# A change to a kernel

A Trainium2 kernel in raw Bass. Each change is traced through the code before it is run; then its result is given, and at the end why.

## The inputs

From the reference program:

~~~python
kernel_name = 'mk_recurrent_d2_jaxref_r4_4890a3'
~~~

The reference program's inputs, by name, type and shape:

~~~text
L0_attn_x: float32 [4, 1024, 512]
L0_attn_Wqkv: float32 [512, 1536]
L0_attn_bqkv: float32 [1536]
L0_attn_Wout: float32 [512, 512]
L0_attn_bout: float32 [512]
L0_attn_slopes: float32 [16]
L0_ffn_w_fc: float32 [2048, 512]
L0_ffn_w_proj: float32 [512, 2048]
L1_attn_wq: float32 [512, 512]
L1_attn_wk: float32 [512, 512]
L1_attn_wv: float32 [512, 512]
L1_attn_wo: float32 [512, 512]
L1_ffn_wq_gate: int32 [1408, 512]
L1_ffn_s_gate: float32 [1408]
L1_ffn_wq_up: int32 [1408, 512]
L1_ffn_s_up: float32 [1408]
L1_ffn_wq_down: int32 [512, 1408]
L1_ffn_s_down: float32 [512]
~~~

## The kernel

This version passes the check below. Parts that the changes do not touch are left out, as marked.

~~~python
import concourse.bass as bass
from concourse import mybir
from contextlib import ExitStack
F32 = mybir.dt.float32
F32R = mybir.dt.float32r
I32 = mybir.dt.int32
BF16 = mybir.dt.bfloat16
ALU = mybir.AluOpType
ACT = mybir.ActivationFunctionType
AX = mybir.AxisListType
P = 128
BATCH, SEQ, DIM, HEADS = 4, 1024, 512, 16
# ... lines 13 to 15 left out
CPB = SEQ // P
KD = DIM // P
HPG = P // HD
# ... lines 19 to 23 left out
def need(eng, sem, count):
    if isinstance(count, int) and count <= 0:
        return
    eng.wait_ge(sem, count)
def live(c, n):
    return not isinstance(c, int) or 0 <= c < n
def ticks(eng, first, loop_from, loop_to, last, tick):
    for t in range(first, loop_from):
# ... lines 32 to 46 left out
def two_pass(pe, out, a_hi, a_lo, w, ks, first, last):
    for k in ks:
        for n, a in enumerate((a_hi, a_lo)):
            mm = pe.matmul(out, a(k), w(k), start=(first and k == ks[0] and n == 0),
                           stop=(last and k == ks[-1] and n == 1))
    return mm
def cap(count, most):
    return min(count, most) if isinstance(count, int) else count
def layer0_attention(nc, x, Wqkv, bqkv, Wout, bout, slopes, s_out, w_fcT, w_projT, sums_out, stage, gamma_w):
# ... lines 56 to 59 left out
    with ExitStack() as ctx:
        sb = lambda name, shape, dt=F32: ctx.enter_context(nc.sbuf_tensor(f"l0_attn_{name}", shape, dt))
        sem = lambda name: ctx.enter_context(nc.semaphore(f"l0_attn_{name}"))
# ... lines 63 to 100 left out
        ps = lambda name, shape: ctx.enter_context(nc.psum_tensor(f"l0_attn_{name}", shape, F32))
# ... lines 102 to 134 left out
        def pieces_of(t, first, per_tick):
            return [n for n in range(per_tick * (t - first), per_tick * (t - first + 1)) if 0 <= n < 2 * PIECES]
# ... lines 137 to 245 left out
        def _(act):
# ... lines 247 to 253 left out
            def split(k):
                act.wait_ge(raw_in[k], 16)
                act.activation(wq_hi[:, k, :], raw_q[:, k, :], ACT.Copy).then_inc(w_hi_made, 1)
# ... lines 257 to 265 left out
            def tick(t, p):
                if t == -1:
                    split(0)
                    split(1)
                if t == 0:
                    split(2)
                    split(3)
# ... lines 273 to 307 left out
        def _(dve):
            def split(k):
                dve.wait_ge(w_hi_made, k + 1)
                dve.tensor_tensor(wq_lo[:, k, :], raw_q[:, k, :], fp32(wq_hi[:, k, :]), ALU.subtract).then_inc(w_lo_made, 1)
# ... lines 312 to 318 left out
            def tick(t, p):
                if isinstance(t, int) and t == -1:
                    split(0)
                    split(1)
                if isinstance(t, int) and t == 0:
                    split(2)
                    split(3)
                    dve.wait_ge(bias_in, 32)
                if isinstance(t, int) and t == 1:
# ... lines 328 to 331 left out
                if isinstance(t, int) and t == 0:
# ... lines 333 to 379 left out
                if live(c, CHUNKS):
                    need(dve, upd_done, c + 1)
                    kp = keep[:, bass.ds(c, 1)] if not isinstance(c, int) else keep[:, c:c + 1]
# ... lines 383 to 397 left out
        def _(pe):
            def turn(bank, src, done):
# ... lines 400 to 407 left out
            def tick(t, p):
                q = (p + 1) % 2
                if isinstance(t, int) and t == -1:
                    pe.wait_ge(made, 4)
                if isinstance(t, int) and t == 0:
                    pe.wait_ge(w_lo_made, KD)
                if isinstance(t, int) and t == 2:
# ... lines 415 to 421 left out
                if live(c, CHUNKS):
                    need(pe, masked_ready, HPG * (c - 1) + HPG)
                    need(pe, qkv_ready, 3 * c + 1)
                    turn(ps_qt, qkv[q][:, 0:DIM], qt_turned)
                    need(pe, qkv_ready, 3 * c + 2)
                    turn(ps_kt, qkv[q][:, DIM:2 * DIM], kt_turned)
# ... lines 428 to 431 left out
                if live(c, CHUNKS):
                    need(pe, s_ready, t - 2)
                    need(pe, xn_ready, c + 1)
                    turn(ps_x, xn[q], x_turned)
# ... lines 436 to 480 left out
def layer0_ffn(nc, x, s_in, stage, gamma_w, x1_out, xt_out, wqkvT, x_tiles, w_tile):
# ... lines 482 to 486 left out
    with ExitStack() as ctx:
        sb = lambda name, shape, dt=F32: ctx.enter_context(nc.sbuf_tensor(f"l0_ffn_{name}", shape, dt))
        sem = lambda name: ctx.enter_context(nc.semaphore(f"l0_ffn_{name}"))
# ... lines 490 to 502 left out
        small = lambda first, count: [w_tile[:, KD * FC + DIM * (first + i):KD * FC + DIM * (first + i + 1)].rearrange("p (k n) -> p k n", k=KD) for i in range(count)]
# ... lines 504 to 519 left out
        ps = lambda name, shape: ctx.enter_context(nc.psum_tensor(f"l0_ffn_{name}", shape, F32))
# ... lines 521 to 546 left out
        def _(sp):
# ... lines 548 to 556 left out
            def tick(t, p):
                if isinstance(t, int) and t == CHUNKS:
# ... lines 559 to 583 left out
        def _(pool):
# ... lines 585 to 597 left out
            def tick(t, p):
                if isinstance(t, int) and t == -1:
# ... lines 600 to 638 left out
        def _(act):
# ... lines 640 to 649 left out
            def tick(t, p):
# ... lines 651 to 663 left out
                for n in range(NF):
                    if live(t, CHUNKS):
# ... lines 666 to 670 left out
                        if isinstance(t, int) and t == 0 and n < 2:
# ... lines 672 to 682 left out
                if live(t, CHUNKS):
                    need(act, quant_h, G_N * t + G_SUM)
                    need(act, h_turned, NF * (t - 1))
                    if isinstance(t, int) and t == 0:
# ... lines 687 to 691 left out
                if isinstance(t, int) and t == CHUNKS + 1:
# ... lines 693 to 696 left out
        def _(dve):
# ... lines 698 to 704 left out
            def tick(t, p):
# ... lines 706 to 786 left out
                if isinstance(t, int) and t == CHUNKS + 1:
# ... lines 788 to 791 left out
        def _(pe):
            def turn(bank, src, done):
# ... lines 794 to 796 left out
            def tick(t, p):
                if isinstance(t, int) and t == -1:
                    pe.wait_ge(made, CONSTANTS)
                if isinstance(t, int) and t == 0:
                    pe.wait_ge(fc_expanded, KD)
                if isinstance(t, int) and t == 2:
                    pe.wait_ge(proj_expanded, KD)
                for n in range(NF):
# ... lines 805 to 811 left out
                    if live(c, CHUNKS):
                        need(pe, quant_h, G_N * c + G_CODES)
                        need(pe, ht_lo_ready, NF * c + n - 1)
                        turn(ps_turn[n % 2], hc[p][:, DIM * n:DIM * n + DIM], h_turned)
                c = t + 1
                if live(c, CHUNKS):
                    need(pe, ln_b, B_N * c + B_CODES)
                    need(pe, xt1_lo_ready, t - 3)
                    turn(ps_turn_x, codes[1 - p], c_turned)
# ... lines 821 to 829 left out
                if live(c, CHUNKS):
# ... lines 831 to 833 left out
                    turn(ps_turn_x, xn1[1 - p], f_turned)
            ticks(pe, *sched, tick)
def layer1_attention(nc, xt_in, wqkvT, rope_cos, rope_sin, yt_out, den_out, woT, gateT, upT, x_tiles, w_tile, wo_hi, wo_lo, stage):
    NT = BATCH * GROUPS
    G3 = 3 * P
    QB = SEQ // DIM
    STEPS = QB * CPB
    RING = 4
    XTS = 4
    PAIR = HPG // 2
    TURNS = CPB // 2
    SUMS = 2
    PER_SUM = CPB // SUMS
    ADDS = HPG // PAIR * (CPB - SUMS)
    R = HD // 2
    with ExitStack() as ctx:
        sb = lambda name, shape, dt=F32: ctx.enter_context(nc.sbuf_tensor(f"l1_attn_{name}", shape, dt))
        sem = lambda name: ctx.enter_context(nc.semaphore(f"l1_attn_{name}"))
        w_hi, w_lo = (w_tile[:, KD * 3 * DIM * i:KD * 3 * DIM * (i + 1)].rearrange("p (g k n) -> p k g n", k=KD, g=GROUPS) for i in range(2))
        cos_t, sin_t = sb("cos_t", [P, CPB, R]), sb("sin_t", [P, CPB, R])
        ident, ones = sb("ident", [P, P]), sb("ones", [P, HD])
        pick_max = sb("pick_max", [P, P], F32R)
        two = lambda name, shape, dt=F32: [sb(f"{name}{i}", shape, dt) for i in range(2)]
        minus_max = sb("minus_max", [P, CPB, P])
        xt = [x_tiles[:, i, :, :, :] for i in range(XTS)]
        x_tok = [sb(f"x_tok{i}", [P, 2, P]) for i in range(4)]
        swapped = sb("swapped", [P, 2 * HPG, R])
        qk_hi, qk_lo = ([w[:, :, :].rearrange("p (a c) n -> p a (c n)", a=2), sb(f"qk_{n}", [P, 2, SEQ], F32R)] for n, w in (("hi", wo_hi), ("lo", wo_lo)))
        ffn_raw = two("ffn_raw", [P, HID], I32)
        max_t = two("max_t", [P, DIM], F32R)
        v = two("v", [P, CPB, P])
        maxima = two("maxima", [P, CPB, HPG, 2])
        probs = [stage[:, HPG * DIM * i:HPG * DIM * (i + 1)].rearrange("p (h n) -> p h n", h=HPG) for i in range(RING)]
        summed = [[sb(f"summed{qb}_{i}", [P, HPG, DIM]) for i in range(SUMS)] for qb in range(QB)]
        y_sb, den_sb = two("y_sb", [P, DIM]), two("den_sb", [P, DIM])
        ps = lambda name, shape: ctx.enter_context(nc.psum_tensor(f"l1_attn_{name}", shape, F32))
        ps_sc = ps("ps_sc", [P, HPG, DIM])
        ps_max = ps("ps_max", [P, PAIR, DIM])
        ps_prep = ps("ps_prep", [P, 4, P])
        ps_y = ps("ps_y", [P, DIM])
        xt_ld = [sem(f"xt_ld{i}") for i in range(XTS)]
        y_den_stored = [sem(f"y_den_stored{i}") for i in range(QB)]
        proj_done, rope_step, proj_read = sem("proj_done"), sem("rope_step"), sem("proj_read")
        qk_turned, hi_ready, lo_ready = sem("qk_turned"), sem("hi_ready"), sem("lo_ready")
        max_done, max_read, max_ready = sem("max_done"), sem("max_read"), sem("max_ready")
        max_turned, max_t_ready = sem("max_turned"), sem("max_t_ready")
        score_done, exp_done, pv_done, added = sem("score_done"), sem("exp_done"), sem("pv_done"), sem("added")
        den_done, den_read, y_copied = sem("den_done"), sem("den_read"), sem("y_copied")
        later_in = sem("later_in")
        made, tabs_in, w_hi_made, others_made = sem("made"), sem("tabs_in"), sem("w_hi_made"), sem("others_made")
        CONSTANTS = 5 + HPG
        added_late, raw_ld, ffn_made, wo_hi_made = sem("added_late"), [sem(f"raw_ld{i}") for i in range(2)], sem("ffn_made"), sem("wo_hi_made")
        block = ctx.enter_context(nc.Block())
        def raw(g):
            tile = (summed[1][0], summed[1][1], summed[0][1])[g - 1]
            return tile[:, :, :].rearrange("p h n -> p (h n)")[:, 0:KD * G3].rearrange("p (k n) -> p k n", k=KD)
        EVENTS = {0: ("turn", 1, 3), 2: ("den", 2, 0), 4: ("turn", 0, 0), 6: ("max", 1, 0),
# ... lines 891 to 897 stand in the diff
            while True:
                t, s = (t, s - 1) if s else (t - 1, STEPS - 1)
                if isinstance(t, int) and t < 0:
                    return None
                e = event(t, s)
                if e:
                    kind, m, i = e
                    return {"proj": (proj_read, CPB * m + i + 1), "turn": (lo_ready, TURNS * m + i + 1),
                            "max": (max_t_ready, QB * m + i + 1), "den": (den_read, QB * m + i + 1)}[kind]
        HALF = CPB // 2
        MAXIMA = ([(j, hp, 0) for j in range(HALF) for hp in range(PAIR)]
                  + [(j, hp, 0) for j in range(HALF, HALF + 2) for hp in range(PAIR)]
# ... lines 910 to 919 stand in the diff
            return (t - 2, 1, s) if s < CPB else (t - 1, 0, s - CPB)
        def quad_index(m, qb, kt):
            return STEPS * m + CPB * qb + kt
        def adds_with(m, qb, kt):
            r = max(kt % PER_SUM, 1)
            return ADDS * (QB * m + qb) + PAIR * ((PER_SUM - 1) * (kt // PER_SUM) + r)
        def shared(m):
            return isinstance(m, int) and m == NT - 1
        def shared_adds(qb, kt):
            return ADDS // PAIR * qb + (PER_SUM - 1) * (kt // PER_SUM) + max(kt % PER_SUM, 1)
        FFN_PIECES = 2 * KD + 2
        def ffn_matrix(n):
            return w_tile[:, HID * n:HID * (n + 1)] if n < 2 * KD else None
        def ffn_piece_at(t, s):
            if not isinstance(t, int) or t < NT:
                return None
            n = STEPS * (t - NT) + s - 12
            return n if 0 <= n < FFN_PIECES else None
        def parity(p, back):
            return (p + back) % 2
        def steps_of(t):
            return range(CPB if isinstance(t, int) and t == 1 else 0, STEPS)
        prep_banks = [ps_prep[:, :, :], ps_y[:, :].rearrange("p (a n) -> p a n", n=P), ps_sc[:, 3, :].rearrange("p (a n) -> p a n", n=P)]
        turn_bank = ps_sc[:, 2, :].rearrange("p (a n) -> p a n", n=P)
# ... lines 944 to 950 stand in the diff
            def load(m, c):
                if live(m, NT):
                    b = c % XTS
                    src = m % BATCH * CPB + c
                    need(sp, proj_done, CPB * m + c - XTS + 1)
                    sp.dma_start(fp32(xt[b][:, :, :, :]).rearrange("p h k n -> p (h k n)"),
                                 xt_in[src if isinstance(m, int) else sp.snap(src)]).then_inc(xt_ld[b], 16)
            def store(m, qb, ready, tile, out):
                if live(m, NT):
                    four = CPB // QB
                    at, grp = m % BATCH * CPB + qb * four, m // BATCH
                    if not isinstance(m, int):
                        at, grp = sp.snap(at), sp.snap(grp)
                    need(sp, ready, QB * m + qb + 1)
                    sp.dma_start(out[bass.ds(at, four), :, bass.ds(grp, 1), :].rearrange("c p a n -> p c (a n)"),
                                 tile[qb][:, :].rearrange("p (c n) -> p c n", n=P)).then_inc(y_den_stored[qb], 16)
            def prologue():
                w_in = wqkvT.rearrange("(k p) g n -> p k g n", p=P)
                for c in range(XTS, CPB):
                    load(0, c)
                for g in range(1, GROUPS):
                    sp.dma_start(raw(g), w_in[:, :, g, :]).then_inc(later_in, 16)
                    load(1, g - 1)
                load(1, 3)
            def load_raw(n):
                need(sp, ffn_made, n - 1)
                if n < 2 * KD:
                    source = (gateT, upT)[n // KD].rearrange("(k p) n -> p k n", p=P)[:, n % KD, :]
                    sp.dma_start(ffn_raw[n % 2][:, :], source).then_inc(raw_ld[n % 2], 16)
                else:
                    k = 2 * (n - 2 * KD)
                    sp.dma_start(ffn_raw[n % 2][:, 0:2 * DIM].bitcast(F32).rearrange("p (k n) -> p k n", k=2),
                                 woT.rearrange("(k p) n -> p k n", p=P)[:, k:k + 2, :]).then_inc(raw_ld[n % 2], 16)
            def load_ahead():
                need(sp, proj_done, CPB * NT)
                for c in range(CHUNKS // CPB):
                    sp.dma_start(fp32(x_tiles[:, c, :, :, :]).rearrange("p h k n -> p (h k n)"), xt_in[c]).then_inc(xt_ld[c], 16)
            def tick(t, p):
                late = isinstance(t, int) and t >= NT
                early = isinstance(t, int) and t == 1
                if not early:
                    load(t, 0)
# ... lines 993 to 1002 left out
                    load_raw(6)
                    load_raw(7)
                store(t - 2, 0, den_read, den_sb, den_out)
                if late and t == NT + 1:
                    load_raw(8)
                    load_raw(9)
                load(t, 4)
                load(t, 5)
                load(t, 6)
                store(t - 2, 1, y_copied, y_sb, yt_out)
                load(t, 7)
                store(t - 2, 1, den_read, den_sb, den_out)
                if late and t == NT:
                    for n in range(2, 6):
                        load_raw(n)
            prologue()
            ticks(sp, *sched, tick)
            for b in range(2):
                sp.wait_ge(y_den_stored[b], 32 * NT)
            for b in range(XTS):
                sp.wait_ge(xt_ld[b], 16 * (CPB // XTS) * NT)
        @block.scalar
        def _(act):
            def projected(m, c, b, bank):
                need(act, rope_step, 4 * (CPB * m + c) + 4)
                need(act, qk_turned, TURNS * m + c // 2 - 1)
                act.activation(x_tok[c % 4][:, :, :], bank[:, 0:2, :], ACT.Copy)
                need(act, pv_done, STEPS * (m - 2) + CPB + c + 1)
                act.activation(v[b][:, c, :], bank[:, 2, :], ACT.Copy).then_inc(proj_read, 1)
            def turned(m, i, b, bank):
                need(act, qk_turned, TURNS * m + i + 1)
                act.activation(qk_hi[b][:, :, 2 * P * i:2 * P * i + 2 * P], bank.rearrange("p (a c) n -> p a (c n)", a=2), ACT.Copy).then_inc(hi_ready, 1)
            def max_copied(m, i, bank):
                need(act, max_turned, QB * m + i + 1)
                act.activation(max_t[i][:, :], bank.rearrange("p a n -> p (a n)"), ACT.Copy).then_inc(max_t_ready, 1)
            def split(g):
                for k in (0, 2):
                    act.activation(w_hi[:, k:k + 2, g, :], raw(g)[:, k:k + 2, :], ACT.Copy).then_inc(w_hi_made, 1)
            def prologue():
                act.dma_start(cos_t[:, :, :], rope_cos.rearrange("(c p) f -> p c f", p=P)).then_inc(tabs_in, 16)
                act.dma_start(sin_t[:, :, :], rope_sin.rearrange("(c p) f -> p c f", p=P)).then_inc(tabs_in, 16)
                for i in range(TURNS - 1):
                    for c in ((0, 1, 2), (3, 4), (5, 6))[i]:
# ... lines 1046 to 1061 stand in the diff
                    m, qb, kt = quad(t, s)
                    if live(m, NT):
                        n = quad_index(m, qb, kt)
                        need(act, pv_done, n - RING + 1)
                        if not isinstance(m, int) or n >= RING:
                            if shared(m) and (qb or kt >= RING):
                                qb_was, kt_was = (CPB * qb + kt - RING) // CPB, (kt - RING) % CPB
                                need(act, added, ADDS * QB * m + shared_adds(qb_was, kt_was))
                                need(act, added_late, shared_adds(qb_was, kt_was))
                            elif qb == 0 and kt < RING:
                                need(act, added, adds_with(m - 1, 1, kt + RING))
                            else:
                                need(act, added, adds_with(m, (CPB * qb + kt - RING) // CPB, (kt - RING) % CPB))
                        for i in range(HPG // PAIR):
                            need(act, score_done, n + 1)
                            hs = slice(PAIR * i, PAIR * i + PAIR)
                            act.activation(probs[kt % RING][:, hs, :], ps_sc[:, hs, :], ACT.Exp, scale=ATT_SCALE).then_inc(exp_done, 1)
                    e = event(t, s)
                    if e:
                        kind, m, i = e
                        if kind == "proj":
                            projected(m, i, p, ps_prep[:, :, :])
                        elif kind == "turn":
                            turned(m, i, parity(p, EVENTS[s][1]), ps_prep[:, :, :])
                        elif kind == "max":
                            max_copied(m, i, ps_prep[:, :, :])
                        else:
                            need(act, den_done, QB * m + i + 1)
                            need(act, y_den_stored[i], 32 * m)
                            act.activation(den_sb[i][:, :], ps_prep[:, :, :].rearrange("p a n -> p (a n)"), ACT.Copy).then_inc(den_read, 1)
                    if kt_of(s) == 0:
                        m, qb = (t - 2, 0) if s == 0 else (t - 2, 1)
                        if live(m, NT):
                            need(act, pv_done, quad_index(m, qb, CPB - 1) + 1)
                            need(act, y_den_stored[qb], 32 * m)
                            act.activation(y_sb[qb][:, :], ps_y[:, :], ACT.Copy).then_inc(y_copied, 1)
            def kt_of(s):
                return s % CPB
            prologue()
            ticks(act, *sched, tick)
        @block.gpsimd
        def _(pool):
# ... lines 1104 to 1113 left out
                    pool.memset(fp32(pick_max[HD * h:HD * h + 1, :]), 1.0).then_inc(made, 1)
            def remainders():
                for g in range(1, GROUPS):
                    for k in (0, 2):
                        pool.wait_ge(w_hi_made, 2 * (g - 1) + k // 2 + 1)
                        pool.tensor_tensor(w_lo[:, k:k + 2, g, :], raw(g)[:, k:k + 2, :], fp32(w_hi[:, k:k + 2, g, :]), ALU.subtract).then_inc(others_made, 1)
                pool.wait_ge(others_made, 2 * (GROUPS - 1))
            def tick(t, p):
                for s in steps_of(t):
                    m, qb, kt = quad(t, s)
                    if live(m, NT) and kt % PER_SUM:
                        total = summed[qb][kt // PER_SUM]
                        n = quad_index(m, qb, kt)
                        for i in range(1 if shared(m) else HPG // PAIR):
                            hs = slice(PAIR * i, PAIR * i + PAIR)
                            need(pool, exp_done, 2 * n + i + 1)
                            if kt % PER_SUM > 1:
                                need(pool, added, ADDS * QB * m + shared_adds(qb, kt - 1) if shared(m) else adds_with(m, qb, kt - 1) - PAIR + i + 1)
                                old = total
                            else:
                                need(pool, den_done, QB * (m - 1) + qb + 1)
                                old = probs[(kt - 1) % RING]
                            pool.tensor_tensor(total[:, hs, :], old[:, hs, :], probs[kt % RING][:, hs, :], ALU.add).then_inc(added, 1)
            constants()
            remainders()
            ticks(pool, *sched, tick)
        @block.vector
        def _(dve):
            def rope(m, c, bank):
                n = CPB * m + c
                x = bank[:, 0:2, :].rearrange("p a (h d) -> p (a h) d", d=HD)
                tab = lambda t, lo, hi: t[:, c, lo:hi].rearrange("p (a f) -> p a f", a=1).to_broadcast([P, 2 * HPG, hi - lo])
                need(dve, proj_done, n + 1)
                dve.tensor_tensor(swapped[:, :, 0:R // 2], x[:, :, R // 2:R], tab(sin_t, 0, R // 2), ALU.mult).then_inc(rope_step, 1)
                dve.tensor_tensor(swapped[:, :, R // 2:R], x[:, :, 0:R // 2], tab(sin_t, R // 2, R), ALU.mult).then_inc(rope_step, 1)
                need(dve, rope_step, 4 * n + 2)
                dve.tensor_tensor(x[:, :, 0:R], x[:, :, 0:R], tab(cos_t, 0, R), ALU.mult).then_inc(rope_step, 1)
                need(dve, rope_step, 4 * n + 3)
                dve.tensor_tensor(x[:, :, 0:R], x[:, :, 0:R], swapped[:, :, :], ALU.add).then_inc(rope_step, 1)
            def low(m, b, i, bank):
                cols = slice(2 * P * i, 2 * P * i + 2 * P)
                need(dve, hi_ready, TURNS * m + i + 1)
# ... lines 1156 to 1166 stand in the diff
                    dve.tensor_reduce(minus_max[:, js, 0:P:HD], maxima[b][:, js, :, :], AX.X, ALU.max, negate=True).then_inc(max_ready, 1)
            def prologue():
                def maxima_of(first, end):
                    for i in range(first, end):
                        maximum(0, 0, i, early_pair(i))
                def early_rope(m, c):
                    need(dve, rope_step, 4 * (CPB * m + c))
                    rope(m, c, early_bank(m, c))
                dve.wait_ge(tabs_in, 32)
                early_rope(0, 0)
                early_rope(0, 1)
                early_rope(0, 2)
                low(0, 0, 0, turn_bank)
                early_rope(0, 3)
                early_rope(0, 4)
                low(0, 0, 1, turn_bank)
                early_rope(0, 5)
# ... lines 1184 to 1205 stand in the diff
                need(dve, exp_done, 2 * quad_index(m, qb, kt) + 2)
                if kt % PER_SUM > 1:
                    need(dve, added_late, shared_adds(qb, kt - 1))
                    old = total
                else:
                    need(dve, den_done, QB * (m - 1) + qb + 1)
                    old = probs[(kt - 1) % RING]
                dve.tensor_tensor(total[:, hs, :], old[:, hs, :], probs[kt % RING][:, hs, :], ALU.add).then_inc(added_late, 1)
            def ffn_piece(n):
                dve.wait_ge(raw_ld[n % 2], 16 * (n // 2 + 1))
                if n == 0:
                    dve.wait_ge(proj_done, CPB * NT)
                if n < 2 * KD:
                    dve.tensor_scalar(ffn_matrix(n), ffn_raw[n % 2][:, :], ZERO_POINT, None, ALU.subtract).then_inc(ffn_made, 1)
                else:
                    k, tile = 2 * (n - 2 * KD), ffn_raw[n % 2][:, 0:2 * DIM].bitcast(F32).rearrange("p (k n) -> p k n", k=2)
                    dve.wait_ge(score_done, quad_index(NT - 2, 1, CPB - 1) + 1)
                    dve.tensor_copy(wo_hi[:, k:k + 2, :], tile).then_inc(wo_hi_made, 1)
                    dve.wait_ge(wo_hi_made, k // 2 + 1)
                    dve.tensor_tensor(wo_lo[:, k:k + 2, :], tile, fp32(wo_hi[:, k:k + 2, :]), ALU.subtract).then_inc(ffn_made, 1)
            def tick(t, p):
                for s in steps_of(t):
                    todo = [(m, parity(p, back), i) for m, back, i in maxes(t, s)]
                    if todo:
                        maximum(*todo[0], ps_max[:, :, :])
# ... lines 1231 to 1241 stand in the diff
                            late_add(qb, kt)
                        n = ffn_piece_at(t, s)
                        if n is not None:
                            ffn_piece(n)
            prologue()
            ticks(dve, *sched, tick)
        @block.tensor
        def _(pe):
            head = lambda h: slice(HD * h, HD * h + HD)
            def scores(m, b, qb, kt, passes):
                n = quad_index(m, qb, kt)
                keys, queries = slice(P * kt, P * kt + P), slice(DIM * qb, DIM * qb + DIM)
                if passes[0] == 0:
                    if kt == 0:
                        need(pe, max_t_ready, QB * m + qb + 1)
                    need(pe, exp_done, 2 * n)
                for i in passes:
                    k, q = ((qk_hi, qk_hi), (qk_hi, qk_lo), (qk_lo, qk_hi), (None, None))[i]
                    for h in range(HPG):
                        r = head(h)
                        lhs, rhs = (k[b][r, 1, keys], q[b][r, 0, queries]) if k else (pick_max[r, :], max_t[qb][r, :])
                        mm = pe.matmul(ps_sc[:, h, :], lhs, rhs, start=(i == 0), stop=(i == 3), skip_group_check=True)
# ... lines 1264 to 1272 stand in the diff
                    mm = pe.matmul(pair[:, a, :], qk_hi[b][r, 0, P * j:P * j + P], qk_hi[b][r, 1, DIM * half:DIM * half + DIM],
                                   start=True, stop=True, skip_group_check=True)
                mm.then_inc(max_done, 1)
            def pv(m, b, qb, kt):
                n = quad_index(m, qb, kt)
                need(pe, exp_done, 2 * n + 2)
                if kt == 0:
                    need(pe, y_copied, QB * m + qb)
                for h in range(HPG):
                    mm = pe.matmul(ps_y[head(h), :], v[b][:, kt, head(h)], probs[kt % RING][:, h, :],
                                   start=(kt == 0), stop=(kt == CPB - 1), skip_group_check=True)
                mm.then_inc(pv_done, 1)
            def project(m, c, bank):
                b, g = c % XTS, m // BATCH
                need(pe, xt_ld[b], 16 * (CPB // XTS * m + c // XTS))
                cols = lambda w: (lambda k: w[:, k, bass.ds(g, 1), :].rearrange("p a n -> p (a n)"))
                three_pass(pe, bank[:, 0:3, :].rearrange("p a n -> p (a n)"), lambda k: xt[b][:, 0, k, :], lambda k: xt[b][:, 1, k, :],
                           cols(w_hi), cols(w_lo), KD, proj_done)
            def turn(m, i, bank):
                need(pe, proj_read, CPB * m + 2 * i + 2)
                for a in range(2):
                    for c in range(2):
                        mm = pe.transpose(bank[:, 2 * a + c, :], x_tok[(2 * i + c) % 4][:, a, :], ident[:, :])
                mm.then_inc(qk_turned, 1)
            def turn_max(m, i, bank):
                need(pe, max_ready, QB * m + i + 1)
                for j in range(HALF):
                    mm = pe.transpose(bank[:, j, :], minus_max[:, HALF * i + j, :], ident[:, :])
                mm.then_inc(max_turned, 1)
            def prepare(t, p, s):
                kind, m, i = event(t, s)
                need(pe, *released(t, s))
                if kind == "proj":
                    project(m, i, ps_prep[:, :, :])
                elif kind == "turn":
                    turn(m, i, ps_prep[:, :, :])
                elif kind == "max":
                    turn_max(m, i, ps_prep[:, :, :])
                else:
                    if shared(m):
                        need(pe, added, ADDS * QB * m + ADDS // PAIR * (i + 1))
                        need(pe, added_late, ADDS // PAIR * (i + 1))
                    else:
                        need(pe, added, ADDS * (QB * m + i + 1))
                    for k in range(SUMS):
                        for h in range(HPG):
                            mm = pe.matmul(ps_prep[head(h), :, :].rearrange("p a n -> p (a n)"), ones[:, :], summed[i][k][:, h, :],
                                           start=(k == 0), stop=(k == SUMS - 1), skip_group_check=True)
                    mm.then_inc(den_done, 1)
            def prologue():
                def early_project(m, c):
                    need(pe, proj_read, CPB * m + c - 2)
                    project(m, c, early_bank(m, c))
                def early_turn(m, i):
                    need(pe, lo_ready, TURNS * m + i)
# ... lines 1328 to 1334 stand in the diff
                early_project(0, 2)
                early_turn(0, 0)
                early_project(0, 3)
                early_project(0, 4)
                early_turn(0, 1)
                early_project(0, 5)
# ... lines 1341 to 1365 stand in the diff
                    m, qb, kt = quad(t, s)
                    mine = (m, parity(p, 0 if s < CPB else 1), qb, kt)
                    first, rest = ((0, 1), (2, 3)) if s % 2 else ((0,), (1, 2, 3))
                    if live(m, NT):
                        scores(*mine, first)
                    if todo:
                        u, b, i = todo[0]
                        maximum(u, b, i, ps_max, N_MAX * u + i)
                    if live(m, NT):
                        scores(*mine, rest)
# ... lines 1376 to 1385 stand in the diff
            ticks(pe, *sched, tick)
def layer1_ffn(nc, x1_in, xt_in, yt_in, den_in, downT, s_gate, s_up, s_down, out, x_tiles, w_tile, wo_hi, wo_lo, stage):
    x1_t = x1_in.rearrange("(c p) d -> c p d", p=P)
    out_t = out.rearrange("b (c p) d -> (b c) p d", p=P)
    KH = HID // P
    CB = 4
    BLOCKS = CHUNKS // CB
    Y_PIECES = GROUPS
    S_AFTER = {4: 0, 6: 1, 8: 2, 10: 3}
    with ExitStack() as ctx:
        sb = lambda name, shape, dt=F32: ctx.enter_context(nc.sbuf_tensor(f"l1_ffn_{name}", shape, dt))
        sem = lambda name: ctx.enter_context(nc.semaphore(f"l1_ffn_{name}"))
        two = lambda name, shape, dt=F32: [sb(f"{name}{i}", shape, dt) for i in range(2)]
        w_gate, w_up = (w_tile[:, KD * HID * i:KD * HID * (i + 1)].rearrange("p (k n) -> p k n", k=KD) for i in range(2))
        w_down = sb("w_down", [P, KH, DIM], F32R)
        sc_gate, sc_up, sc_down = sb("sc_gate", [P, KH]), sb("sc_up", [P, KH]), sb("sc_down", [P, DIM])
        yt, den = [stage[:, DIM * (14 + i):DIM * (15 + i)].rearrange("p (g n) -> p g n", g=GROUPS) for i in range(2)], two("den", [P, GROUPS, P])
        xt_ld = sem("xt_ld")
        yt_den_ld = [sem(f"yt_den_ld{i}") for i in range(2)]
        w_rows = lambda w: w.rearrange("(k p) n -> p k n", p=P)
        def load_xt(sp, t):
            for i in range(CB):
                src = CB * t + i
                sp.dma_start(fp32(x_tiles[:, i, :, :, :]).rearrange("p h k n -> p (h k n)"),
                             xt_in[src if isinstance(t, int) else sp.snap(src)]).then_inc(xt_ld, 16)
        PIECE = 3
        PIECE_AFTER = {6: 0, 8: 1, 9: 2, 10: 3}
        raw_down = two("raw_down", [P, PIECE, DIM], I32)
        raw_ld = [sem(f"raw_ld{i}") for i in range(2)]
        down_made, scales_in = sem("down_made"), sem("scales_in")
        def piece_of(n):
            return slice(PIECE * n, min(PIECE * n + PIECE, KH))
        ht_hi, ht_lo = (sb(f"ht_{n}", [P, KH, CB * P], F32R) for n in ("hi", "lo"))
        rows = lambda first, count: [stage[:, DIM * (first + i):DIM * (first + i + 1)] for i in range(count)]
        gate, mixed = rows(0, 2), rows(2, 2)
        yt_hi, yt_lo = two("yt_hi", [P, GROUPS, P], F32R), two("yt_lo", [P, GROUPS, P], F32R)
        s_sb, x1, g_sb, res = rows(4, CB), rows(8, 2), rows(10, 2), rows(12, 2)
        ps = lambda name: [ctx.enter_context(nc.psum_tensor(f"l1_ffn_{name}{i}", [P, DIM], F32)) for i in range(2)]
        ps_gate, ps_up, ps_s, ps_down = ps("ps_gate"), ps("ps_up"), ps("ps_s"), ps("ps_down")
        x1_ld, stored = ([sem(f"{n}{i}") for i in range(2)] for n in ("x1_ld", "stored"))
        inverted, y_scaled, yt_hi_ready, yt_lo_ready = sem("inverted"), sem("y_scaled"), sem("yt_hi_ready"), sem("yt_lo_ready")
        gate_done, up_done, silu_done, mixed_ready = sem("gate_done"), sem("up_done"), sem("silu_done"), sem("mixed_ready")
# ... lines 1428 to 1433 left out
        def _(sp):
            def load_y(t, i):
                if live(t, BLOCKS):
                    b, c = i % 2, CB * t + i
                    src = c if isinstance(t, int) else sp.snap(c)
# ... lines 1439 to 1442 left out
            def load_x1(t, i):
                b, c = i % 2, CB * t + i
                need(sp, added, c - 1)
                sp.dma_start(x1[b][:, :], x1_t[c if isinstance(t, int) else sp.snap(c)]).then_inc(x1_ld[b], 16)
            def store(t, i):
                b, c = i % 2, CB * t + i
                need(sp, added, c + 1)
                sp.dma_start(out_t[c if isinstance(t, int) else sp.snap(c)], res[b][:, :]).then_inc(stored[b], 16)
# ... lines 1451 to 1460 left out
            def tick(t, p):
                load_y(t, 2)
                load_y(t, 3)
                if isinstance(t, int) and t == 0:
# ... lines 1465 to 1468 left out
                if isinstance(t, int) and t == 0:
# ... lines 1470 to 1533 left out
        def _(dve):
            def tick(t, p):
                for j in range(KH):
# ... lines 1537 to 1547 left out
                    if isinstance(t, int) and t == 0 and j in PIECE_AFTER:
# ... lines 1549 to 1576 left out
        def _(pe):
            def product(out_bank, w, j):
                for k in range(KD):
                    for half in range(2):
                        mm = pe.matmul(out_bank[:, :].rearrange("p (c n) -> p c n", n=P), w[:, k, P * j:P * j + P], x_tiles[:, :, half, k, :], start=(k == half == 0), stop=(k == KD - 1 and half == 1))
                return mm
            def tick(t, p):
# ... lines 1584 to 1599 left out
                for i in range(CB):
                    c, cols = CB * t + i, slice(P * i, P * i + P)
                    if isinstance(t, int) and t == i == 0:
# ... lines 1603 to 1657 left out
~~~

## The check

Each version is built for the chip and then run in the instruction-level simulator with its race detector on. The run must end, and the outputs must be finite and agree with the reference within bounds. A version can fail by a data race, a semaphore race, a deadlock, NaN or inf, wrong values, a read of memory that it has not written, or a refusal by the build. The simulator fills memory that was never written with NaN and refuses most reads of bytes that still belong to an earlier tile.

## Change 1, to the kernel above

~~~diff
--- before.py
+++ after.py
@@ -891,7 +891,10 @@
                   8: ("turn", 0, 1), 10: ("den", 2, 1), 12: ("turn", 0, 2), 14: ("max", 1, 1)}
         for c in range(CPB):
             EVENTS[2 * c + 1] = ("proj", 0, c)
+        FIRST_EVENTS = {8: ("proj", 1, 3), 10: ("turn", 1, 1)}
         def event(t, s):
+            if isinstance(t, int) and t == 1 and s in FIRST_EVENTS:
+                return FIRST_EVENTS[s]
             kind, back, i = EVENTS[s]
             return (kind, t - back, i) if live(t - back, NT) else None
         def released(t, s):
@@ -910,10 +913,18 @@
                   + [(j, hp, 1) for j in range(HALF) for hp in range(PAIR)]
                   + [(j, hp, 0) for j in range(HALF + 2, CPB) for hp in range(PAIR)]
                   + [(j, hp, 1) for j in range(HALF, CPB) for hp in range(PAIR)])
+        FIRST_MAXIMA = [(j, hp, half) for qb in range(QB) for half in range(QB) for j in range(HALF * qb, HALF * qb + HALF) for hp in range(PAIR)]
         N_MAX = len(MAXIMA)
-        FIRST_LATE, LAST_QB0 = 10, 19
-        TURNS_FOR = {0: 2, 8: 3, 12: 4}
+        FIRST_LATE, LAST_QB0, EARLY_MAXIMA = 10, 19, 18
+        TURNS_FOR, FIRST_TURNS_FOR = {0: 2, 8: 3, 12: 4}, {0: 2, 8: 4}
+        def maximum_of(m, i):
+            return (FIRST_MAXIMA if isinstance(m, int) and m == 0 else MAXIMA)[i]
+        def last_of_qb0(m):
+            return N_MAX // QB - 1 if isinstance(m, int) and m == 0 else LAST_QB0
         def maxes(t, s):
+            if isinstance(t, int) and t == 1:
+                first = EARLY_MAXIMA + 3 * (s - CPB)
+                return [(i // N_MAX, 1 - i // N_MAX, i % N_MAX) for i in range(first, first + 3)]
             first = 2 * s + FIRST_LATE
             return [(t - 1 + i // N_MAX, 1 - i // N_MAX, i % N_MAX) for i in (first, first + 1) if live(t - 1 + i // N_MAX, NT)]
         def quad(t, s):
@@ -944,7 +955,7 @@
         def early_bank(m, c):
             return prep_banks[(CPB * m + c + 1) % 3]
         def early_pair(i):
-            return ps_sc[:, 0:PAIR, :] if i <= LAST_QB0 and i % 2 == 0 else ps_max[:, :, :]
+            return ps_sc[:, 0:PAIR, :] if i % 2 == 0 else ps_max[:, :, :]
         sched = (1, 2, NT, NT + 1)
         @block.sync
         def _(sp):
@@ -1046,16 +1057,15 @@
                         projected(0, c, 0, early_bank(0, c))
                     turned(0, i, 0, turn_bank)
                 projected(0, 7, 0, early_bank(0, 7))
+                projected(1, 0, 1, early_bank(1, 0))
                 turned(0, 3, 0, turn_bank)
-                projected(1, 0, 1, early_bank(1, 0))
                 act.wait_ge(later_in, 16 * (GROUPS - 1))
                 split(1)
                 projected(1, 1, 1, early_bank(1, 1))
+                split(2)
                 turned(1, 0, 1, turn_bank)
-                split(2)
                 projected(1, 2, 1, early_bank(1, 2))
                 split(3)
-                projected(1, 3, 1, early_bank(1, 3))
                 max_copied(0, 0, turn_bank)
             def tick(t, p):
                 for s in steps_of(t):
@@ -1156,11 +1166,11 @@
                 dve.tensor_tensor(qk_lo[b][:, :, cols], bank.rearrange("p (a c) n -> p a (c n)", a=2),
                                   fp32(qk_hi[b][:, :, cols]), ALU.subtract).then_inc(lo_ready, 1)
             def maximum(m, b, i, pair):
-                j, hp, half = MAXIMA[i]
+                j, hp, half = maximum_of(m, i)
                 need(dve, max_done, N_MAX * m + i + 1)
                 dve.tensor_reduce(maxima[b][:, j, PAIR * hp:PAIR * hp + PAIR, half:half + 1], pair, AX.X, ALU.max).then_inc(max_read, 1)
-                if i in (LAST_QB0, N_MAX - 1):
-                    qb = int(i != LAST_QB0)
+                if i in (last_of_qb0(m), N_MAX - 1):
+                    qb = int(i == N_MAX - 1)
                     js = slice(HALF * qb, HALF * (qb + 1))
                     need(dve, max_turned, QB * (m - 1) + qb + 1)
                     need(dve, max_read, N_MAX * m + i + 1)
@@ -1184,22 +1194,18 @@
                 maxima_of(0, 2)
                 early_rope(0, 6)
                 maxima_of(2, 4)
+                early_rope(0, 7)
                 low(0, 0, 2, turn_bank)
-                early_rope(0, 7)
-                maxima_of(4, 7)
+                maxima_of(4, 6)
+                early_rope(1, 0)
+                maxima_of(6, 8)
                 low(0, 0, 3, turn_bank)
-                maxima_of(7, 8)
-                early_rope(1, 0)
-                maxima_of(8, 11)
                 early_rope(1, 1)
-                maxima_of(11, 14)
+                maxima_of(8, 12)
                 low(1, 1, 0, turn_bank)
-                maxima_of(14, 15)
                 early_rope(1, 2)
-                maxima_of(15, 18)
-                early_rope(1, 3)
                 dve.wait_ge(made, CONSTANTS)
-                maxima_of(18, 26)
+                maxima_of(12, EARLY_MAXIMA)
             def late_add(qb, kt):
                 m, hs = NT - 1, slice(PAIR, HPG)
                 total = summed[qb][kt // PER_SUM]
@@ -1231,11 +1237,13 @@
                     e = event(t, s - 1) if s else None
                     if e and e[0] == "turn":
                         low(e[1], parity(p, EVENTS[s - 1][1]), e[2], ps_prep[:, :, :])
-                    for a in todo[1:]:
+                    for a in todo[1:2]:
                         maximum(*a, ps_max[:, :, :])
                     e = event(t, s)
                     if e and e[0] == "proj":
                         rope(e[1], e[2], ps_prep[:, :, :])
+                    for a in todo[2:]:
+                        maximum(*a, ps_max[:, :, :])
                     if isinstance(t, int) and t >= NT:
                         m, qb, kt = quad(t, s - 1) if s else quad(t - 1, STEPS - 1)
                         if m == NT - 1 and kt % PER_SUM:
@@ -1264,9 +1272,10 @@
                 if passes[-1] == 3:
                     mm.then_inc(score_done, 1)
             def maximum(m, b, i, pair, read):
-                j, hp, half = MAXIMA[i]
-                if i in TURNS_FOR:
-                    need(pe, hi_ready, TURNS * m + TURNS_FOR[i])
+                j, hp, half = maximum_of(m, i)
+                turns = FIRST_TURNS_FOR if isinstance(m, int) and m == 0 else TURNS_FOR
+                if i in turns:
+                    need(pe, hi_ready, TURNS * m + turns[i])
                 need(pe, max_read, read)
                 for a in range(PAIR):
                     r = head(PAIR * hp + a)
@@ -1328,7 +1337,7 @@
                     turn(m, i, turn_bank)
                 def maxima_of(first, end):
                     for i in range(first, end):
-                        maximum(0, 0, i, early_pair(i), i if i > LAST_QB0 else i - 1)
+                        maximum(0, 0, i, early_pair(i), i - 1)
                 pe.wait_ge(made, CONSTANTS)
                 early_project(0, 0)
                 early_project(0, 1)
@@ -1341,25 +1350,21 @@
                 maxima_of(0, 2)
                 early_project(0, 6)
                 maxima_of(2, 4)
+                early_project(0, 7)
                 early_turn(0, 2)
-                early_project(0, 7)
-                maxima_of(4, 7)
+                maxima_of(4, 6)
+                early_project(1, 0)
+                maxima_of(6, 8)
                 early_turn(0, 3)
-                maxima_of(7, 8)
-                early_project(1, 0)
-                maxima_of(8, 11)
                 early_project(1, 1)
-                maxima_of(11, 14)
+                maxima_of(8, 12)
                 early_turn(1, 0)
-                maxima_of(14, 15)
                 early_project(1, 2)
-                maxima_of(15, 18)
-                early_project(1, 3)
-                maxima_of(18, 21)
+                maxima_of(12, EARLY_MAXIMA)
                 need(pe, lo_ready, TURNS + 1)
                 turn_max(0, 0, turn_bank)
-                maxima_of(21, 26)
-                need(pe, proj_read, CPB + 4)
+                need(pe, proj_read, CPB + 3)
+                need(pe, max_read, EARLY_MAXIMA - 1)
             def tick(t, p):
                 for s in steps_of(t):
                     todo = [(u, parity(p, back), i) for u, back, i in maxes(t, s)]
@@ -1376,10 +1381,12 @@
                     m, qb, kt = quad(t, s - 1) if s else quad(t - 1, STEPS - 1)
                     if live(m, NT):
                         pv(m, parity(p, 0 if s <= CPB else 1), qb, kt)
-                    for u, b, i in todo[1:]:
+                    for u, b, i in todo[1:2]:
                         maximum(u, b, i, ps_max, N_MAX * u + i)
                     if event(t, s):
                         prepare(t, p, s)
+                    for u, b, i in todo[2:]:
+                        maximum(u, b, i, ps_max, N_MAX * u + i)
                 if isinstance(t, int) and t == 1:
                     pe.wait_ge(others_made, 2 * (GROUPS - 1))
             prologue()
~~~

### Trace

1. The hunks in order, with HD = 32, HPG = 4, NT = 16, CPB = 8, STEPS = 16, QB = 2, TURNS = 4, N_MAX = 32.
 - Events: at t == 1, s = 8 becomes ("proj", 1, 3) and s = 10 becomes ("turn", 1, 1). `released` is unchanged.
 - Tables: FIRST_MAXIMA order for m = 0, EARLY_MAXIMA = 18, FIRST_TURNS_FOR, and three maxima a step at t = 1.
 - `early_pair`: every even i goes to ps_sc banks 0 and 1, every odd i to ps_max.
 - Act prologue: `projected(1, 0)` earlier, `split(2)` earlier, `projected(1, 3)` gone.
 - DVE `maximum`: new table, end of qb 0 at i = 15 for m = 0.
 - DVE prologue: reordered, `early_rope(1, 3)` gone, maxima stop at 18.
 - DVE tick: third maximum after the rope.
 - PE `maximum`: new table and hi_ready counts.
 - PE prologue: read count i - 1 for all, reordered, `early_project(1, 3)` gone, closing waits proj_read 11 and max_read 17.
 - PE tick: third maximum after `prepare`.

2. The tables. FIRST_MAXIMA gives 0-7 = (j 0-3, half 0), 8-15 = (j 0-3, half 1), 16-23 = (j 4-7, half 0), 24-31 = (j 4-7, half 1). Entry 0 reads columns 0-511, so 2 turns; entry 8 reads keys 512-1023, so 4 turns. `{0: 2, 8: 4}` fits. Query half 0 is complete at i = 15, and `last_of_qb0(0)` = 32 // 2 - 1 = 15. At t = 1, s = 8 yields 18, 19, 20; s = 12 yields 30, 31 and m = 1's entry 0; s = 15 yields 39, 40, 41, that is m = 1, entries 7, 8, 9. At t = 2, s = 0, `first` = 10 gives m = 1, entry 10. The sequence has no gap.

3. Do early maxima overwrite an unread bank? Entry i waits for max_read >= i - 1, so entries 0 to i - 2 are read, and i - 2 is the previous user of that bank pair. For i = 17 the wait is 16 and entry 15 has been read. The last ps_sc entry is 16; `need(pe, max_read, EARLY_MAXIMA - 1)` = 17 covers its read before `scores` writes banks 0 and 1. Closed.

4. Projection banks: (8m + c + 1) % 3 gives 0 for (1, 0), 1 for (1, 1), 2 for (1, 2). `early_project` waits for proj_read n - 2, which covers the projection three back. `turn_bank` is ps_sc bank 2: `early_turn(1, 0)` waits lo_ready 4, and `turn_max(0, 0, turn_bank)` follows `need(pe, lo_ready, TURNS + 1)`. Closed.

5. Does moving `projected(1, 0)` before `turned(0, 3)` overwrite x_tok or form a cycle? It writes x_tok[0] after qk_turned >= 4 + 0 - 1 = 3; turn(0, 2) was the last reader of x_tok[0] and turn(0, 3) reads x_tok[2] and [3]. Its rope_step 36 comes from `early_rope(1, 0)`, which on DVE follows maxima 4 and 5 and precedes 6 to 8. PE issues `early_project(1, 0)` between the same groups, with proj_read >= 6. Turn(0, 3) comes afterwards on PE, Act and DVE alike. No cycle.

6. The rest of the prologue. PE entry 8 waits hi_ready 4, made by `turned(0, 3)`, whose PE turn is already issued. `projected(1, 2)` writes x_tok[2] after qk_turned >= 4, so turn(0, 3) has read it. Entry 15 on DVE raises max_ready to 1, and `turn_max` needs exactly 1; PE has issued 12 to 17 before it. `max_copied(0, 0)` supplies max_t_ready 1. The prologue runs through.

7. proj_read at the end of the prologue. It is incremented only in `projected`. Calls: (0, 0) to (0, 7), then (1, 0), (1, 1), (1, 2), a total of 11. `need(pe, proj_read, CPB + 3)` = 11 passes.

8. PE in tick 1. `sched = (1, 2, NT, NT + 1)` starts with an integer t = 1, and `steps_of(1)` is 8 to 15. At s = 8: scores pass 0, entry 18 (max_read 18), scores passes 1 to 3, entry 19 (max_read 19), then `if event(t, s): prepare(t, p, s)`. Entries 18 and 19 are read by DVE as todo[0] and todo[1:2] without needing a projection, so PE reaches `prepare`.

9. What does `prepare(1, p, 8)` wait for? The event is ("proj", 1, 3). Before building it, `need(pe, *released(t, s))` runs. `released(1, 8)` steps back to (1, 7). 7 is not in FIRST_EVENTS, so `event(1, 7)` reads EVENTS[7] = ("proj", 0, 3), and live(1, 16) gives ("proj", 1, 3). Step 7 never runs in tick 1, but `released` does not consult `steps_of`. The result is `(proj_read, CPB * m + i + 1)` = (proj_read, 12).

10. Who can raise proj_read from 11 to 12? Only Act's `projected(1, 3)` at s = 8. It first executes `need(act, rope_step, 4 * (CPB * m + c) + 4)` = 48. DVE's prologue ropes end with (1, 2), leaving rope_step at 44. DVE's `rope(1, 3)` at s = 8 starts with `need(dve, proj_done, n + 1)` = 12. proj_done stands at 11 and its twelfth increment comes from `project(1, 3)` on PE, which sits behind the wait of step 9. The cycle is PE → Act → DVE → PE.

11. Could another increment satisfy it? Later `projected` calls are behind Act's blocked one on the same queue. The ScalarE and VectorE queues are strict FIFO, as the Trainium skill's PSUM page states, and TensorE's look-ahead pulls only LDWEIGHTS ahead, so no later project overtakes. In the old version the event at s = 8 was turn(1, 1), and the same count 12 had already been met by the prologue's `projected(1, 3)`. That supplier left the prologue while the computed count stayed.

12. Remaining places. At s = 9 `released` gives ("proj", 1, 3), 12, which would be right; at s = 10 it gives 13 and at s = 11 lo_ready 6, both right. At t = 1, s = 11 the todo is 27, 28, 29; entry 32 (m = 1, entry 0) appears at s = 12, wanting hi_ready 6 from `turned(1, 1)` at s = 10. These are consistent. The third maximum on ps_max waits N_MAX * u + i, all prior entries read. Only s = 8 is broken.

13. Weighing. The prologue's PSUM reuse, x_tok reuse and maxima order close by their counts, so no earlier race is found. The wait proj_read >= 12 in front of the very projection that produces the twelfth count cannot be met on any schedule. PE, Act and DVE stop in layer 1 attention at tick 1, step 8. The forecast is a deadlock.

Verdict before the run: it deadlocks (chance of passing: 3 in 100).

### Result

The version deadlocked.

~~~text
DeadlockException: Deadlock detected!
simulate(): machine quiescent with 19 timeline(s) still parked — deadlock:
  core 0 I-5984: parked on SemWait { wait: SyncWait { sync_type: semaphore, id: 198, ant_name: Some("l1_attn_proj_done"), wait_mode: sem_ge_imm, wait_value: Some(12), wait_reg: None }, receive_overhead_ns: 0 }
  core 0 I-6349: parked on SemWait { wait: SyncWait { sync_type: semaphore, id: 199, ant_name: Some("l1_attn_rope_step"), wait_mode: sem_ge_imm, wait_value: Some(48), wait_reg: None }, receive_overhead_ns: 4 }
  core 0 I-7255: parked on SemWait { wait: SyncWait { sync_type: semaphore, id: 210, ant_name: Some("l1_attn_exp_done"), wait_mode: sem_ge_imm, wait_value: Some(3), wait_reg: None }, receive_overhead_ns: 35 }
  core 0 I-7947: parked on SemWait { wait: SyncWait { sync_type: semaphore, id: 198, ant_name: Some("l1_attn_proj_done"), wait_mode: sem_ge_imm, wait_value: Some(12), wait_reg: None }, receive_overhead_ns: 7 }
[cut]
~~~

## Trying a fix

Steps 9 to 11 found it. `rope_step` 48 is Act's wait in `projected(1, 3)`; `proj_done` 12 is needed by DVE's `rope(1, 3)` and SP's `load(1, 7)`; `exp_done` 3 is Pool's first add. PE's `proj_read` 12 is not among the lines before the cut.

~~~diff
--- before.py
+++ after.py
@@ -901,4 +901,6 @@
             while True:
                 t, s = (t, s - 1) if s else (t - 1, STEPS - 1)
+                if isinstance(t, int) and t == 1 and s < CPB:
+                    return proj_read, CPB + 3
                 if isinstance(t, int) and t < 0:
                     return None
~~~

Only `released(1, 8)` reaches the new return, so PE waits for `proj_read` 11, which the prologue supplies. That count covers the last reader of `ps_prep` and, through Act's wait for `rope_step` 44, the last read of `swapped`. The turn at step 10 has parity back 2, equal to 0. The main risk is a race or a count in steps 9 to 15 or in left-out lines that the deadlock hid; the printed counts close, so passing is likely. Chance of passing: 88 in 100.

The patched version passed the check.

The run confirms that the wait computed by `released(1, 8)` was the fault, and that steps 9 to 15 of tick 1 and all later ticks hold in the check; the patched version was not run on a chip. The patch cures the fault and adds no order: PE's prologue already ends with the same wait. Nothing of the change is given up. `EVENTS[s][1]` still ignores `FIRST_EVENTS` for parity, harmless here because a back of 2 equals 0.

## Why change 1 failed

The rule comes from the code: a wait must not need an increment that depends on what it guards. In the old kernel the same count was computed at step 8, but it guarded turn(1, 1), and the prologue's own `projected(1, 3)` had already supplied it. A chip would hang too (not run); the Trainium skill's page on hangs lists unsatisfiable semaphore waits as a cause.

The trace in hindsight. The forecast of a deadlock was right, by the real cause. Steps 9 and 10 decided it.

The parked waits settle that Act and DVE ran through the prologue to the twelfth projection. The patched version differs from the failing one only in `released`, which supports step 12's finding that nothing else in tick 1 fails the check.

To carry over. When work moves out of a prologue into the first trip of a pipelined loop, evaluate each wait count derived from the event table at the first executed step, and check that steps the first trip skips are not counted as done.
